# Macaron block: expert-choice feed-forward, differential attention, second expert-choice feed-forward

A Trainium2 kernel in Tile, and a series of changes to it. Each change is traced through the code, then its result is given.

All 8 batches of 512 tokens stay in SBUF as `x_sb`, and two `ffn` passes enclose one `attention` pass that walks 176 blocks, 11 for each batch and head-group phase. A block's scores, energies, exponentials, weighting, transposes and value products are spread over the tensor, vector, scalar and GpSimd engines and over several following blocks. Side work (norms, rope projections, values, output projections, and part of the second feed-forward during the last batch) is registered by `placer` at a block offset and a named slot, and `fill` issues a slot's entries in the order of registration. PSUM is eight tags `b0` to `b7` with one slot each; tiles taken from `MISC` alternate between `b6` and `b7`. Under `tc.manual_schedule()` each engine takes its instructions in the order of the code, and the semaphores come from the tiles' reads and writes and from the dependencies that `fill` adds for "pool".

## The inputs

The reference program's inputs, by name, type and shape:

~~~text
L0_attn_x: float32 [8, 512, 512]
L0_attn_Wq: float32 [512, 1024]
L0_attn_Wk: float32 [512, 256]
L0_attn_Wv: float32 [512, 128]
L0_attn_Wo: float32 [512, 512]
L0_attn_lq1: float32 [16, 32]
L0_attn_lq2: float32 [16, 32]
L0_attn_lk1: float32 [16, 32]
L0_attn_lk2: float32 [16, 32]
L0_attn_rms_w: float32 [32]
L0_ffn_router_w: float32 [512, 16]
L0_ffn_router_b: float32 [16]
L0_ffn_expert_w: float32 [512, 512]
L0_ffn_expert_b: float32 [512]
~~~

## The kernel

This version passes the check below. Parts that the changes do not touch are left out, as marked.

~~~python
from contextlib import ExitStack
from types import SimpleNamespace
import concourse.bass as bass
import concourse.tile as tile
from concourse import mybir
from concourse._compat import with_exitstack
from concourse.masks import make_identity
F32 = mybir.dt.float32
I32 = mybir.dt.int32
AF = mybir.ActivationFunctionType
ALU = mybir.AluOpType
AX = mybir.AxisListType
PSUM = bass.MemoryType.PSUM
P = 128
B, S, E = 8, 512, 512
NT = B * S // P
TPB = S // P
EC = E // P
H, KVH, D = 16, 4, 32
R = H // KVH
NEXP = 16
TOPK = B * S // NEXP
LAM_INIT = 0.8 - 0.6 * 1.0
LN_EPS = 1e-5
RMS_EPS = 1e-8
BIG = 1e30
C_COSQ, C_SINQ, C_COSK, C_SINK = 0, S, 2 * S, 3 * S
C_SWAP = 4 * S
C_BLK = C_SWAP + P
C_LOW = C_BLK + P
C_SEG = C_LOW + P
C_ALL = C_SEG + B
# ... lines 33 to 52 left out
):
# ... lines 54 to 56 left out
    keep = ctx.enter_context(tc.tile_pool(name="keep", bufs=1))
    x_sb = [keep.tile([P, TPB, E], F32, name=f"x{b}", tag=f"x{b}") for b in range(B)]
    rb_sb = keep.tile([P, NEXP], F32, name="rb_sb")
    nc.gpsimd.dma_start(rb_sb, router_b.partition_broadcast(P))
    cst = keep.tile([P, 2 * S], F32, name="cst")
    cosk, sink = cst[:, :S], cst[:, S:]
    ident = keep.tile([P, P], F32, name="ident")
    make_identity(nc, ident)
    mpos = keep.tile([P, S], F32, name="mpos")
    nc.gpsimd.memset(mpos, 0.0)
    nc.gpsimd.affine_select(
        out=mpos, in_=mpos, compare_op=ALU.is_ge, fill=BIG, base=S - P, pattern=[[-1, S]],
        channel_multiplier=1,
    )
    hsum = keep.tile([P, 32], F32, name="hsum")
    nc.gpsimd.memset(hsum, 1.0 / D)
    for base, mult in ((0, 1), (D - 1, -1)):
        nc.gpsimd.affine_select(
            out=hsum, in_=hsum, compare_op=ALU.is_ge, fill=0.0, base=base,
            pattern=[[-D * mult, 32]], channel_multiplier=mult,
        )
    idle = keep.tile([P, 1], F32, name="idle")
    nc.vector.tensor_reduce(
        idle, ident.rearrange("p (c k) -> p c k", c=4)[:, :, 4:], AX.XY, ALU.add
    )
    ln_eps = keep.tile([P, 1], F32, name="ln_eps")
    nc.gpsimd.memset(ln_eps, LN_EPS)
    sum4 = keep.tile([P, NEXP], F32, name="sum4")
    def pool(name, side):
        stack = ExitStack()
        p = stack.enter_context(tc.tile_pool(name=name, bufs=1, side=side, reuse_waits="tile"))
        return SimpleNamespace(tile=p.tile, close=stack.close)
    banks = ctx.enter_context(tc.tile_pool(name="ps", bufs=1, space=PSUM))
    turns = {}
    def bank(of, name, shape=(P, S)):
        n = turns[of] = turns.get(of, -1) + 1
        return banks.tile(list(shape), F32, name=name, tag=f"b{of[n % len(of)]}")
    MISC = (6, 7)
    PRE_UPDATES = {4: 2, 5: 1, 6: 1, 7: 1, 8: 1, 9: 1, 10: 1, 11: 2, 12: 2, 13: 3, 14: 3, 15: 3, 16: 3, 17: 4}
    PRE_PRODUCTS = {0: 4, 5: 3}
    EARLY = [
        ((0, 0, 1, 1), 1, (2, 2, 3, 3), (3, 3, 4, 4), 5, 8, (5, 6, 7, 8)),
        ((2, 2, 3, 3), 4, (5, 5, 6, 6), (6, 7, 7, 8), 9, 10, (9, 10, 11, 12)),
    ]
    DRAIN = (0, 0, 1, 1, 1, 1, 2, 2, 2, 2, 1, 1, 1)
    ctx.enter_context(tc.manual_schedule())
    tiny = ctx.enter_context(tc.tile_pool(name="tiny", bufs=2))
    wpool = pool("weights", "left")
    wq_sb = wpool.tile([P, EC, 2 * H * D], F32, name="wq_sb")
    wk_sb = wpool.tile([P, EC, 2 * KVH * D], F32, name="wk_sb")
    wv_sb = wpool.tile([P, EC, KVH * D], F32, name="wv_sb")
    wo_sb = keep.tile([P, 2, 2, E], F32, name="wo_sb")
    rms_sb = keep.tile([P, 1], F32, name="rms_sb")
    over = keep.tile([P, 2, 4, R], F32, name="over")
    nc.gpsimd.memset(over, -1.0)
    neglam = over.rearrange("p g (q a) r -> p (g q) a r", a=2)[:, :, 1, :]
    def load_weights():
# ... lines 114 to 127 left out
    lsum = [keep.tile([P, H], F32, name=f"lsum{n}", tag=f"lsum{n}") for n in range(2)]
    lqk = {}
    def lambda_load(n, a, c):
        def do(pool):
            lqk[n] = [pool.tile([P, H, D], F32, name=f"l{m}t{n}", tag=f"l{m}t") for m in "qk"]
            nc.sync.dma_start(lqk[n][0], a.partition_broadcast(P))
            nc.sync.dma_start(lqk[n][1], c.partition_broadcast(P))
        return do
    def lambda_products(n):
        return lambda pool: nc.gpsimd.tensor_mul(lqk[n][0], lqk[n][0], lqk[n][1])
    def lambda_sums(n):
        return lambda pool: nc.vector.tensor_reduce(lsum[n], lqk[n][0], AX.X, ALU.add)
    def lambda_exp(n):
        return lambda pool: nc.scalar.activation(lsum[n], lsum[n], AF.Exp)
    def lambda_end(wp):
        nc.gpsimd.tensor_sub(lsum[1], lsum[1], lsum[0])
        nc.gpsimd.tensor_scalar(
            neglam, lsum[1].rearrange("p (g r) -> p g r", r=R), -LAM_INIT, None, ALU.add
        )
    def scale_wo_rows(wp):
        nc.gpsimd.tensor_scalar(rms_sb, rms_sb, 1.0 - LAM_INIT, None, ALU.mult)
    def scale_wo(q):
        def do(wp):
            nc.gpsimd.tensor_scalar(
                wo_sb[:, q // 2, q % 2], wo_sb[:, q // 2, q % 2], rms_sb, None, ALU.mult
            )
        return do
# ... lines 155 to 163 left out
    def ffn(f):
        home, at = {}, {}
        buf, mvs, rstds, nmrs, xns, tps, lgps, lgT, lgs, held = ({} for _ in range(10))
        def new(kind, name, shape, dtype=F32, tag=None, **kw):
            return home[kind].tile(list(shape), dtype, name=f"{name}{f}", tag=tag or kind, **kw)
        def load():
            held["rwp"] = new("we", "rwp", [P, EC, 32], tag="rwp")
            nc.vector.memset(held["rwp"], 0.0)
            nc.sync.dma_start(
                held["rwp"][:, :, :NEXP], router_w.rearrange("(c p) n -> p c n", p=P)
            )
            held["we"] = new("we", "we", [P, EC, E])
            nc.sync.dma_start(held["we"], expert_w.rearrange("(c p) n -> p c n", p=P))
        def load_bias():
            held["eb"] = new("we", "eb", [P, E], tag="eb")
            nc.sync.dma_start(held["eb"], expert_b.partition_broadcast(P))
        def load_choice():
            held["sel"] = new("sel", "sel", [P, C_ALL - C_BLK])
            nc.sync.dma_start(held["sel"], consts[:, C_BLK:])
        def stats_tile(b, i):
            if i == 0:
                mvs[b] = tiny.tile([P, TPB, 2], F32, name=f"mv{f}_{b}", tag="mv")
            s6 = tiny.tile([P, 6], F32, name=f"s6{f}_{b}_{i}", tag="s6")
            nc.vector.bn_stats(s6, x_sb[b][:, i, :])
            nc.vector.bn_aggr(mvs[b][:, i, :], s6)
        def stats_root(b):
            rstds[b] = tiny.tile([P, TPB], F32, name=f"rstd{f}_{b}", tag="rstd", bufs=3)
            nc.scalar.activation(rstds[b], mvs[b][:, :, 1], AF.Ln, bias=ln_eps)
            nc.scalar.activation(rstds[b], rstds[b], AF.Exp, scale=-0.5)
        def stats_shift(b):
            nmrs[b] = tiny.tile([P, TPB], F32, name=f"nmr{f}_{b}", tag="nmr", bufs=3)
            nc.vector.scalar_tensor_tensor(
                nmrs[b], mvs[b][:, :, 0], -1.0, rstds[b], ALU.mult, ALU.mult
            )
        def stats(b):
            for i in range(TPB):
                stats_tile(b, i)
            stats_root(b)
            stats_shift(b)
        def normalise(b, tiles=range(TPB), engine=nc.gpsimd):
            first = None
            for i in tiles:
                xns[b, i] = new("xn", f"xn{b}_{i}_", [P, E], bufs=4)
                ins = engine.tensor_scalar(
                    xns[b, i], x_sb[b][:, i, :], rstds[b][:, i : i + 1], nmrs[b][:, i : i + 1],
                    ALU.mult, ALU.add,
                )
                first = first or ins
            return first
        def turn_pe(b, i):
            tps[b, i] = bank(at["tp"], f"tp{f}_{b}_{i}")
            xn = xns.pop((b, i))
            for c in range(EC):
                nc.tensor.transpose(
                    tps[b, i][:, c * P : (c + 1) * P], xn[:, c * P : (c + 1) * P], ident
                )
        def turn_put(b, i):
            if b not in buf:
                buf[b] = new(f"y{b}", f"y{b}_", [P, TPB, E])
            nc.scalar.copy(buf[b][:, i, :], tps.pop((b, i)))
        def turn(b, tiles):
            for i in tiles:
                turn_pe(b, i)
                turn_put(b, i)
        def logits_pe(b):
            lgps[b] = bank(at["lgp"], f"lgp{f}_{b}")
            xT = buf[b].rearrange("p i (c t) -> p c i t", c=EC)
            for c in range(EC):
                nc.tensor.matmul(
                    lgps[b][32 * c : 32 * (c + 1), :], held["rwp"][:, c, :], xT[:, c], start=True,
                    stop=True, tile_position=(0, 32 * c),
                )
        def logits_put(b):
            lgT[b] = new("lgT", f"lgT{b}_", [P, S], bufs=2)
            nc.scalar.copy(lgT[b], lgps.pop(b))
        def sums_pe(b):
            lgs[b] = bank(at["lg"], f"lg{f}_{b}", [P, TPB, NEXP])
            for i in range(TPB):
                nc.tensor.matmul(
                    lgs[b][:, i, :], lgT[b][:, i * P : (i + 1) * P], sum4, start=True, stop=True
                )
        def sums_put(b):
            if "l" not in held:
                held["l"] = new("l", "l", [P, B, TPB, NEXP])
            nc.vector.tensor_tensor(
                held["l"][:, b], lgs.pop(b), rb_sb.unsqueeze(1).to_broadcast([P, TPB, NEXP]),
                ALU.add,
            )
        products = [(b, i, c) for b in range(B) for i in range(TPB) for c in range(EC)]
        def product():
            b, i, c = products.pop(0)
            if c == 0:
                held["yps"] = bank(at["y"], f"yps{f}_{b}_{i}")
            nc.tensor.matmul(
                held["yps"], buf[b][:, i, c * P : (c + 1) * P], held["we"][:, c, :],
                start=(c == 0), stop=(c == EC - 1),
            )
            return (b, i, held["yps"]) if c == EC - 1 else None
        def product_put(b, i, yps):
            nc.scalar.copy(buf[b][:, i, :], yps)
        def product_bias(b, i):
            return nc.gpsimd.tensor_tensor(buf[b][:, i, :], buf[b][:, i, :], held["eb"], ALU.add)
        def expert(count):
            for _ in range(count):
                done = product() if products else None
                if done:
                    product_put(*done)
                    product_bias(*done[:2])
# ... lines 272 to 289 left out
        def arrive(b, soon=-1):
            def first():
                turn(b, (0, 1))
                if b > 0:
                    expert(2)
            def second():
                turn(b, (2, 3))
                ahead = 2 if b > soon else 1
                if b + ahead < B:
                    stats(b + ahead)
                if b + 1 < B:
                    normalise(b + 1)
                if b > 0:
                    expert(1)
            def third():
# ... lines 305 to 311 left out
                if b == 5:
                    softmax(0)
            return first, second, third
        def search(per_bit, behind):
            blk, low = held["sel"][:, :P], held["sel"][:, P : 2 * P]
            seg = held["sel"][:, C_SEG - C_BLK : C_SEG - C_BLK + B]
            softmax(1)
            expert(6)
            tp = bank(at["tp"], f"tps{f}", [P, TPB, P])
            for i in range(TPB):
                nc.tensor.transpose(
                    tp[:, i, :], held["pr"][:, i].rearrange("p b n -> p (b n)"), ident
                )
            expert(2)
            st = new("xn", "sT", [P, S], bufs=4)
            nc.vector.tensor_copy(st, tp.rearrange("p i t -> p (i t)"))
            thr = tiny.tile([P, 1], I32, name=f"thr{f}", tag="thr", bufs=1)
            nc.vector.memset(thr, 0)
            gt = new("xn", "gt", [P, S], bufs=4)
            for bit in range(29, -1, -1):
                cand = tiny.tile([P, 1], I32, name=f"cand{f}_{bit}", tag="cand")
                nc.vector.tensor_scalar(cand, thr, 1 << bit, None, ALU.bitwise_or)
                cnt = tiny.tile([P, 1], F32, name=f"cnt{f}_{bit}", tag="cnt")
                nc.vector.tensor_scalar(
                    gt, st, cand.bitcast(F32), None, ALU.is_ge, ALU.add, accum_out=cnt
                )
                tot = bank(at["tot"], f"tot{f}_{bit}", [P, 1])
                nc.tensor.matmul(tot, blk, cnt, start=True, stop=True)
                expert(per_bit[bit % len(per_bit)])
                ge = tiny.tile([P, 1], I32, name=f"ge{f}_{bit}", tag="ge")
                nc.vector.tensor_scalar(ge, tot, TOPK - 0.5, None, ALU.is_ge)
                nc.vector.scalar_tensor_tensor(
                    thr, ge, bit, thr, ALU.logical_shift_left, ALU.bitwise_or
                )
            tf = thr.bitcast(F32)
            cg = tiny.tile([P, 1], F32, name=f"cg{f}", tag="cg", bufs=1)
            ce = tiny.tile([P, 1], F32, name=f"ce{f}", tag="ce", bufs=1)
            eq = new("xn", "eq", [P, S], bufs=4)
            nc.vector.tensor_scalar(eq, st, tf, None, ALU.is_equal, ALU.add, accum_out=ce)
            nc.vector.tensor_scalar(gt, st, tf, None, ALU.is_gt, ALU.add, accum_out=cg)
            expert(behind[0])
            tot = bank(at["tot"], f"tote{f}", [P, 1])
            nc.tensor.matmul(tot, low, ce, start=True, stop=False)
            nc.tensor.matmul(tot, blk, cg, start=False, stop=True)
            expert(behind[1])
            rank = new("xn", "rank", [P, S], bufs=4)
            nc.vector.tensor_tensor_scan(rank, eq, eq, 0.0, ALU.add, ALU.max)
            nc.vector.tensor_tensor(rank, rank, eq, ALU.mult)
            nc.vector.scalar_tensor_tensor(gt, st, tf, st, ALU.is_ge, ALU.mult)
            need = tiny.tile([P, 1], F32, name=f"need{f}", tag="need", bufs=1)
            nc.vector.tensor_scalar(need, tot, -1.0, float(TOPK), ALU.mult, ALU.add)
            nc.vector.tensor_scalar(need, need, 0.0, None, ALU.max)
            nc.vector.scalar_tensor_tensor(gt, rank, need, gt, ALU.is_le, ALU.mult)
            cps = bank(at["tot"], f"cps{f}", [P, TPB, B])
            for i in range(TPB):
                nc.tensor.matmul(
                    cps[:, i, :], gt[:, i * P : (i + 1) * P], seg, start=True, stop=True
                )
            held["wt"] = tiny.tile([P, TPB, B], F32, name=f"wt{f}", tag="wt", bufs=1)
            nc.vector.tensor_scalar(held["wt"], cps, 0.5, None, ALU.mult)
        def update(b, i):
            nc.vector.scalar_tensor_tensor(
                x_sb[b][:, i, :], buf[b][:, i, :], held["wt"][:, i, b : b + 1],
                x_sb[b][:, i, :], ALU.mult, ALU.add,
            )
        return SimpleNamespace(**{n: v for n, v in locals().items() if n != "f"})
    def attention(f0, f1, home, first_end, projections_end, drain):
        QSCALE = -1.0 / float(D) ** 0.5
        def misc(name):
            return bank(MISC, name)
        def norm_steps(at, b, st):
            mv = tiny.tile([P, TPB, 2], F32, name=f"mv{b}", tag="a_mv", bufs=1)
            rstd = tiny.tile([P, TPB], F32, name=f"rstd{b}", tag="a_rstd", bufs=1)
            nmr = tiny.tile([P, TPB], F32, name=f"nmr{b}", tag="a_nmr", bufs=1)
            hs, ps = {}, {}
            def stats(i):
                s6 = tiny.tile([P, 6], F32, name=f"s6_{b}_{i}", tag="a_s6")
                nc.vector.bn_stats(s6, x_sb[b][:, i, :])
                nc.vector.bn_aggr(mv[:, i, :], s6)
            def scale():
                nc.scalar.activation(rstd, mv[:, :, 1], AF.Ln, bias=ln_eps)
                nc.scalar.activation(rstd, rstd, AF.Exp, scale=-0.5)
            def shift():
                nc.vector.scalar_tensor_tensor(
                    nmr, mv[:, :, 0], -1.0, rstd, ALU.mult, ALU.mult
                )
            def apply(i):
                where, tag = home["h"]
                hs[i] = where.tile([P, E], F32, name=f"h{b}_{i}", tag=tag, bufs=2)
                return nc.gpsimd.tensor_scalar(
                    hs[i], x_sb[b][:, i, :], rstd[:, i : i + 1], nmr[:, i : i + 1],
                    ALU.mult, ALU.add,
                )
            def turn(i):
                ps[i] = misc(f"htp{b}_{i}")
                for c in range(EC):
                    nc.tensor.transpose(
                        ps[i][:, c * P : (c + 1) * P], hs[i][:, c * P : (c + 1) * P], ident
                    )
            def put(i):
                if i == 0:
                    st["hT"] = home["hT"].tile([P, EC, S], F32, name=f"hT{b}", tag="hT")
                nc.scalar.copy(
                    st["hT"][:, :, i * P : (i + 1) * P],
                    ps[i].rearrange("p (c t) -> p c t", c=EC),
                )
            for i in range(TPB):
                at((0, 0, 3, 3)[i], "dve", lambda i=i: stats(i))
                at((6, 6, 8, 9)[i], "pool", lambda i=i: apply(i))
                at((7, 8, 10, 10)[i], "short", lambda i=i: turn(i))
                at((7, 8, 10, 10)[i], "act mid", lambda i=i: put(i))
            at(4, "act", scale)
            at(5, "mid", shift)
        def value_steps(at, o, b, st):
            t = {}
            def pe(h):
                if h == 0:
                    t["ps"] = misc(f"vps{b}")
                for i in (2 * h, 2 * h + 1):
                    for c in range(EC):
                        nc.tensor.matmul(
                            t["ps"][:, i * P : (i + 1) * P],
                            st["hT"][:, c, i * P : (i + 1) * P], wv_sb[:, c, :],
                            start=(c == 0), stop=(c == EC - 1),
                        )
            def act():
                st["v"] = home["v"].tile([P, TPB, KVH * D], F32, name=f"v{b}", tag="v", bufs=2)
                nc.scalar.copy(st["v"].rearrange("p i d -> p (i d)"), t["ps"])
            at(o, "long", lambda: pe(0))
            at(o, "long 2", lambda: pe(1))
            at(o + 1, "act first", act)
        def rope_steps(at, o, b, gp, n, st):
            name = f"r{b}_{gp}_{n}"
            c0 = gp * P if n == 0 else (gp * R + n - 1) * P
            w = wk_sb if n == 0 else wq_sb
            t = {}
            def pe(h):
                if h == 0:
                    t["ps"] = misc(f"{name}_ps")
                for c in (2 * h, 2 * h + 1):
                    nc.tensor.matmul(
                        t["ps"], w[:, c, c0 : c0 + P], st["hT"][:, c, :],
                        start=(c == 0), stop=(c == EC - 1),
                    )
            def dve():
                f = 1.0 if n == 0 else QSCALE
                out = home[f"kq{gp}"].tile([P, S], F32, name=name, tag=f"kq{gp}_{n}")
                st["kq"][gp][n] = out
                nc.vector.scalar_tensor_tensor(out, t["ps"], f, cosk, ALU.mult, ALU.mult)
                by = home["by"].tile([P, S], F32, name=f"{name}_by", tag="by", bufs=2)
                nc.vector.scalar_tensor_tensor(by, t["ps"], -f, sink, ALU.mult, ALU.mult)
                t["sw"] = home["sw"].tile([P, S], F32, name=f"{name}_sw", tag="sw", bufs=2)
                to = t["sw"].rearrange("(h two) t -> two h t", two=2)
                of = by.rearrange("(h two) t -> two h t", two=2)
                for two in range(2):
                    nc.sync.dma_start(to[two], of[1 - two])
            def pool():
                out = st["kq"][gp][n]
                return nc.gpsimd.tensor_add(out, out, t["sw"])
            at(o, "long", lambda: pe(0))
            at(o, "long 2", lambda: pe(1))
            at(o + 1, "mid", dve)
            at(o + 2, "pool", pool)
        def finish_steps(at, os, b, i, st):
            name = f"f{b}_{i}"
            t = {}
            def square():
                t["sq"] = home["sq"].tile([P, 4, P], F32, name=f"{name}_sq", tag="sq", bufs=2)
                t["u"] = tiny.tile([P, H], F32, name=f"{name}_u", tag="u")
                z2 = st["z2"][:, i * H : (i + 1) * H]
                nc.scalar.activation(t["sq"], st["aT"][i], AF.Square)
                nc.scalar.activation(t["u"], z2, AF.Square, scale=RMS_EPS**0.5)
            def sums():
                t["ss"] = misc(f"{name}_ss")
                for c in range(4):
                    nc.tensor.matmul(
                        t["ss"][32 * c : 32 * (c + 1), :P], hsum, t["sq"][:, c, :],
                        start=True, stop=False, tile_position=(0, 32 * c),
                    )
                for c in range(4):
                    nc.tensor.matmul(
                        t["ss"][32 * c : 32 * c + 4, :P], t["u"][:, 4 * c : 4 * c + 4], ident,
                        start=False, stop=True, tile_position=(0, 32 * c),
                    )
            def root():
                r = t["r"] = tiny.tile([P, P], F32, name=f"{name}_r", tag="r")
                nc.scalar.activation(r, t["ss"][:, :P], AF.Ln, bias=idle)
                nc.scalar.activation(r, r, AF.Exp, scale=-0.5)
            def turn():
                t["f"] = misc(f"{name}_f")
                for c in range(4):
                    for q in range(4):
                        nc.tensor.matmul(
                            t["f"][q * D : (q + 1) * D, c * P : (c + 1) * P],
                            ident[:, 32 * c + q : 32 * c + q + 1].to_broadcast([P, D]), t["r"],
                            start=True, stop=True, tile_position=(0, q * D),
                        )
            def norm():
                t["an"] = home["sq"].tile([P, 4, P], F32, name=f"{name}_an", tag="sq", bufs=2)
                nc.vector.tensor_tensor(
                    t["an"], st["aT"][i], t["f"].rearrange("p (c q) -> p c q", c=4), ALU.mult
                )
            def pe(h):
                if h == 0:
                    t["o"] = misc(f"{name}_o")
                for c in (2 * h, 2 * h + 1):
                    nc.tensor.matmul(
                        t["o"], t["an"][:, c, :], wo_sb[:, c // 2, c % 2, :],
                        start=(c == 0), stop=(c == 3),
                    )
            def residual():
                nc.vector.tensor_add(x_sb[b][:, i, :], x_sb[b][:, i, :], t["o"])
            o0, o1, o2, o3, o4 = os
            at(o0, "act", square)
            at(o1, "short", sums)
            at(o1, "act mid", root)
            at(o3, "short", turn)
            at(o3, "dve", norm)
            at(o4, "long", lambda: pe(0))
            at(o4, "long 2", lambda: pe(1))
            at(o4 + 1, "mid", residual)
        def scores(u):
            i, n = u["i"], u["n"]
            kq = u["st"]["kq"][u["gp"]]
            u["sc"] = [
                bank((j,), f"sc{u['id']}_{j}")
                for j in range(4)
            ]
            for r, head in enumerate(u["heads"]):
                for j in range(4):
                    nc.tensor.matmul(
                        u["sc"][j][:, r * n : (r + 1) * n],
                        kq[1 + head][j * D : (j + 1) * D, i * P : (i + 1) * P],
                        kq[0][j * D : (j + 1) * D, :n], start=True, stop=True,
                    )
        def energies(u, js):
            n, nr = u["n"], u["nr"]
            if js[0] == 0:
                u["e"] = home["e"].tile([P, 4, S], F32, name=f"e{u['id']}", tag="e", bufs=2)
                u["nb"] = tiny.tile([P, 4 * R], F32, name=f"nb{u['id']}", tag="nb", bufs=4)
                u["z"] = tiny.tile([P, 2, 4 * R], F32, name=f"z{u['id']}", tag="z", bufs=4)
            for j in js:
                for r in range(nr):
                    c = j * nr + r
                    nc.vector.tensor_tensor_reduce(
                        out=u["e"][:, j, r * n : (r + 1) * n],
                        in0=u["sc"][j][:, r * n : (r + 1) * n], in1=mpos[:, S - n :],
                        scale=1.0, scalar=3e38, op0=ALU.add, op1=ALU.min,
                        accum_out=u["nb"][:, c : c + 1],
                    )
        def exps(u):
            n, nr = u["n"], u["nr"]
            for j in range(4):
                for r in range(nr):
                    c = j * nr + r
                    e = u["e"][:, j, r * n : (r + 1) * n]
                    nc.scalar.activation(
                        e, e, AF.Exp, bias=u["nb"][:, c : c + 1], scale=-1.0,
                        accum_out=u["z"][:, 0, c : c + 1],
                    )
        def factors(u):
            nr, h = u["nr"], u["heads"]
            z1 = u["z"][:, 1, : 4 * nr]
            nc.vector.reciprocal(z1, u["z"][:, 0, : 4 * nr])
            z1 = z1.rearrange("p (j r) -> p j r", j=4)
            nc.gpsimd.tensor_tensor(
                z1, z1, over[:, u["gp"], :, h[0] : h[-1] + 1 : 2 if nr == 2 else 1], ALU.mult
            )
        def weigh(u):
            n, nr = u["n"], u["nr"]
            if nr == R:
                z = u["z"][:, :, : 4 * nr].rearrange("p k (q a r) -> p k q a r", q=2, a=2)
                fac = tiny.tile([P, 2, R], F32, name=f"fac{u['id']}", tag="fac")
                nc.gpsimd.tensor_tensor(fac, z[:, 1, :, 1, :], z[:, 0, :, 0, :], ALU.mult)
                for par in range(2):
                    e = u["e"][:, 2 * par + 1, :].rearrange("p (r n) -> p r n", r=nr)
                    nc.gpsimd.tensor_tensor(
                        e, e, fac[:, par, :].unsqueeze(2).to_broadcast([P, R, n]), ALU.mult
                    )
            else:
                for par in range(2):
                    j = 2 * par + 1
                    for r in range(nr):
                        c = j * nr + r
                        e = u["e"][:, j, r * n : (r + 1) * n]
                        nc.gpsimd.tensor_scalar(
                            e, e, u["z"][:, 1, c : c + 1], u["z"][:, 0, c - nr : c - nr + 1],
                            ALU.mult, ALU.mult,
                        )
            ed = u["e"].rearrange("p (q a) s -> p q a s", a=2)[:, :, 1, : nr * n]
            ed = ed.rearrange("p q (r n) -> p q r n", r=nr)[:, :, :, n - P :]
            for e in (ed[:, :, 0],) if nr == 1 else (ed[:, 0], ed[:, 1]):
                nc.gpsimd.affine_select(
                    out=e, in_=e, compare_op=ALU.is_ge, fill=-BIG, base=0,
                    pattern=[[0, max(nr, 2)], [-1, P]], channel_multiplier=1,
                )
        def difference(u):
            n, nr = u["n"], u["nr"]
            u["t"] = home["t"].tile([P, 2, S], F32, name=f"t{u['id']}", tag="t", bufs=3)
            u["nm"] = tiny.tile([P, 2, R], F32, name=f"nm{u['id']}", tag="nm", bufs=4)
# ... lines 612 to 620 left out
        def exps2(u):
            n, nr, gp, i = u["n"], u["nr"], u["gp"], u["i"]
            z2 = u["st"]["z2"]
            for par in range(2):
                for r, rr in enumerate(u["heads"]):
                    col = i * H + (gp * 2 + rr % 2) * 4 + par * 2 + rr // 2
                    t = u["t"][:, par, r * n : (r + 1) * n]
                    nc.scalar.activation(
                        t, t, AF.Exp, bias=u["nm"][:, par, r : r + 1], scale=-1.0,
                        accum_out=z2[:, col : col + 1],
                    )
        def turn_pe(u):
            n, nr, i = u["n"], u["nr"], u["i"]
            if u["first"]:
                u["unit"]["eT"] = home["eT"].tile(
# ... lines 636 to 650 left out
        def turn_copy(u, par):
            nr, i = u["nr"], u["i"]
            w0 = 0 if u["first"] else nr
            o = u["unit"]["eT"][:, par, :, w0 : w0 + nr, :]
            s = u["tp"][par][:, : (i + 1) * nr * P].rearrange(
                "p (c r t) -> p c r t", c=i + 1, r=nr
            )
            if par == 0:
                nc.vector.tensor_copy(o, s)
            else:
                nc.scalar.copy(o, s)
        def values_pe(u):
# ... lines 663 to 666 left out
            for c in range(i + 1):
                for par in range(2):
                    g = 2 * gp + par
                    for rh in range(2):
                        p0 = (2 * par + rh) * D
                        nc.tensor.matmul(
# ... lines 673 to 675 left out
                            ),
                            start=(c == 0), stop=(c == i), tile_position=(0, p0),
                        )
        def values_out(u):
            gp, i, w = u["gp"], u["i"], u["width"] // 2
            c0 = 2 * gp + u["heads"][0] % 2
            if c0 == 0:
                u["st"]["aT"][i] = home["aT"].tile(
                    [P, 4, P], F32, name=f"aT{u['id']}", tag=f"aT{i}"
                )
            nc.vector.tensor_copy(
                u["st"]["aT"][i][:, c0 : c0 + w, :].rearrange("p r t -> p (r t)"),
                u["av"][:, : w * P],
            )
        slots = {}
        def placer(k0):
            return lambda o, slot, fn: slots.setdefault((k0 + o, slot), []).append(fn)
        def fill(k, slot, after=None):
            if slot == "act mid":
                fill(k, "act first")
            for fn in slots.pop((k, slot), ()):
                first = fn()
                if after is not None:
                    tc.add_manual_dep(
                        first.ins, after.ins.name,
                        mybir.DependencyInfo(
                            mybir.DependencyClass.Sync, mybir.DependencyReason.DATA
                        ),
                        reason="order",
                    )
        def new_batch():
            return dict(kq=[{}, {}], aT={})
        blocks = []
        starts = []
        for b in range(B):
            for gp in range(2):
                starts.append(len(blocks))
                for i in range(TPB):
                    for unit in (
                        [[(0, 1, 2, 3)]], [[(0, 2)], [(1, 3)]], [[(0,), (2,)], [(1,), (3,)]],
                    )[min(i, 2)]:
                        info = {}
                        for heads in unit:
                            blocks.append(dict(
                                id=f"{b}_{gp}_{i}_{heads[0]}", b=b, gp=gp, i=i,
                                n=(i + 1) * P, nr=len(heads), heads=heads, unit=info,
                                width=len(heads) * len(unit), first=heads is unit[0],
                                last=heads is unit[-1],
                            ))
        K = len(blocks)
        starts.append(K)
        sts = {}
        def plan(ph):
            b, gp = divmod(ph, 2)
            at = placer(starts[ph])
            if gp == 0:
                if b < B:
                    for n, o in enumerate((0, 0, 1, 2, 3)):
                        rope_steps(at, o, b, 1, n, sts[b])
                    if b + 1 < B:
                        sts[b + 1] = new_batch()
                        norm_steps(at, b + 1, sts[b + 1])
                if b > 0:
                    finish_steps(at, (0, 1, 2, 4, 5), b - 1, 2, sts[b - 1])
                    finish_steps(at, (3, 5, 5, 7, 8), b - 1, 3, sts[b - 1])
            else:
                if b + 1 < B:
                    for n, o in enumerate((0, 0, 1, 2, 4)):
                        rope_steps(at, o, b + 1, 0, n, sts[b + 1])
                    value_steps(at, 2, b + 1, sts[b + 1])
                finish_steps(at, (4, 5, 5, 7, 9), b, 0, sts[b])
                finish_steps(at, (6, 7, 8, 9, 10), b, 1, sts[b])
                if b == B - 1:
                    for n, os in enumerate(EARLY):
                        early_steps(at, n, *os)
        def early_steps(at, b, o_stats, o_root, o_norm, o_turn, o_logits, o_sums, o_prod):
            done = {}
            for i in range(TPB):
                at(o_stats[i], "dve", lambda i=i: f1.stats_tile(b, i))
                at(o_norm[i], "pool", lambda i=i: f1.normalise(b, (i,)))
                at(o_turn[i], "short", lambda i=i: f1.turn_pe(b, i))
                at(o_turn[i], "act mid", lambda i=i: f1.turn_put(b, i))
                def products(i=i):
                    done[i] = [f1.product() for c in range(EC)][-1]
                at(o_prod[i], "long", products)
                at(o_prod[i] + 1, "act first", lambda i=i: f1.product_put(*done[i]))
                at(o_prod[i] + 1, "pool", lambda i=i: f1.product_bias(b, i))
            at(o_root, "act", lambda: f1.stats_root(b))
            at(o_root + 1, "mid", lambda: f1.stats_shift(b))
            at(o_logits, "short", lambda: f1.logits_pe(b))
            at(o_logits, "act mid", lambda: f1.logits_put(b))
            at(o_sums, "short", lambda: f1.sums_pe(b))
            at(o_sums, "dve", lambda: f1.sums_put(b))
        sts[0] = new_batch()
        order = ("short", "long", "long 2", "act mid", "mid", "dve", "act", "pool")
        pre = placer(-20)
        norm_steps(pre, 0, sts[0])
        for n in range(R + 1):
            rope_steps(pre, 12 + n, 0, 0, n, sts[0])
        updates = [(b, i) for b in range(1, B) for i in range(TPB)]
        def update_some(count):
            for _ in range(min(count, len(updates))):
                f0.update(*updates.pop(0))
        for o, count in PRE_UPDATES.items():
            pre(o, "dve", lambda count=count: update_some(count))
        for o, count in PRE_PRODUCTS.items():
            pre(o, "short", lambda count=count: f0.expert(count))
        for k in range(-20, -2):
            for slot in order:
                fill(k, slot)
        assert not updates and not f0.products
        first_end()
        value_steps(placer(-2), 0, 0, sts[0])
        for k in (-2, -1):
            for slot in order:
                fill(k, slot)
        PLACES = (1, 0, 1, 2, 2, 0, 0, 0, 0, 0, 2, 0, 0, 0, 1, 0, 0, 0, 0, 0, 0, 0)
        def scores_next(k):
            if k + 1 < K:
                blocks[k + 1]["st"] = sts[blocks[k + 1]["b"]]
                scores(blocks[k + 1])
        for k in range(K + 13):
            u = blocks[k] if k < K else None
            u1, uE, u2, u3 = (blocks[k - d] if 0 <= k - d < K else None for d in (1, 2, 3, 4))
            if k in starts:
                ph = starts.index(k)
                if ph == 2 * B - 1:
                    projections_end()
                plan(ph)
                if ph < 2 * B and ph % 2 == 0:
                    sts[ph // 2]["z2"] = tiny.tile(
                        [P, TPB * H], F32, name=f"z2_{ph // 2}", tag="z2"
                    )
            if u is not None:
                u["st"] = sts[u["b"]]
            if k == 0:
                scores(u)
            if u2 is not None:
                turn_pe(u2)
            if u3 is not None and u3["last"]:
                values_pe(u3)
            fill(k, "short")
            if u1 is not None:
                factors(u1)
                weigh(u1)
            if u is not None:
                energies(u, (0,))
            if u is not None:
                energies(u, (1, 2, 3))
            place = PLACES[k % len(PLACES)]
            if place == 0:
                scores_next(k)
            if uE is not None:
                exps2(uE)
            if u is not None:
                exps(u)
            fill(k, "act mid")
            fill(k, "mid")
            if u2 is not None:
                turn_copy(u2, 0)
            if u2 is not None:
                turn_copy(u2, 1)
            fill(k, "long")
            if place == 1:
                scores_next(k)
            fill(k, "long 2")
            if place == 2:
                scores_next(k)
            if u3 is not None and u3["last"]:
                values_out(u3)
            fill(k, "dve")
            if u1 is not None:
                difference(u1)
            fill(k, "act")
            fill(k, "pool", after=u1 and u1["diff"])
            if k >= K:
                drain(k - K)
        assert not slots, list(slots)
    f0, f1 = ffn(0), ffn(1)
    Y = [f"y{b}" for b in range(B)]
    SMALL = ("xn", "lgT", "l", "mx", "pr")
    CHOICE = ("sel",)
    first_y, first_b, first_s = (
        pool("first_y", "right"), pool("first_b", "right"), pool("first_s", "left")
    )
    f0.home.update(dict.fromkeys([*Y[1:], "we"], first_y), y0=first_b)
    f0.home.update(dict.fromkeys(SMALL + CHOICE, first_s))
    f0.at.update(tp=(0, 1), y=(2, 3, 4), lgp=(5,), lg=(6,), tot=(7,))
    nc.scalar.preload_act_table_set("natural_log_exp_and_others")
# ... lines 865 to 872 left out
    load_weights()
    nc.gpsimd.tensor_copy(sum4, ident[:, :NEXP])
    for j in range(1, 4):
        nc.gpsimd.tensor_tensor(sum4, sum4, ident[:, 32 * j : 32 * j + NEXP], ALU.add)
# ... lines 877 to 894 left out
    def first_end():
        first_y.close()
        opened["out"], opened["blocks"] = pool("out", "right"), pool("blocks", "right")
        home.update(aT=opened["out"], sq=opened["out"], h=(opened["out"], "sq"))
        home.update(dict.fromkeys(("kq1", "v", "e", "t", "eT"), opened["blocks"]))
    def projections_end():
        proj.close()
        wpool.close()
        opened["early"] = pool("early", "left")
        f1.home.update(dict.fromkeys([*Y[:3], "we", *SMALL], opened["early"]))
        f1.at.update(tp=MISC, y=MISC, lgp=MISC, lg=MISC)
        f1.load()
        f1.load_bias()
    def blocks_end():
        opened["blocks"].close()
        opened["late"] = pool("late", "right")
        f1.home.update(dict.fromkeys([*Y[3:], *CHOICE], opened["late"]))
        f1.load_choice()
# ... lines 913 to 947 left out
_OUT = ((B, S, E), "float32")
# ... lines 949 to 965 left out
def kernel(**inputs):
# ... lines 967 to 991 left out
    args = [
        nc.dram_tensor(n, v.shape, mybir.dt.from_np(v.dtype), kind="ExternalInput").ap()
        for n, v in arrays.items()
    ]
    args.append(
        nc.dram_tensor("out_dram", _OUT[0], mybir.dt.from_np(np.dtype(_OUT[1])), kind="ExternalOutput").ap()
# ... lines 998 to 1003 left out
~~~

## The check

Each version is built for the chip and then run in the instruction-level simulator with its race detector on. The run must end, and the outputs must be finite and agree with the reference within bounds. A version can fail by a data race (a PSUM bank conflict among them), a semaphore race, a deadlock, NaN or inf, wrong values, a read of memory that it has not written, or a refusal by the build. The simulator fills memory that was never written with NaN and refuses most reads of bytes that still belong to an earlier tile. Tile gives a tile its slot at its first write; tiles of one tag take their slots in the order in which the code first writes them, while other ready work may be reordered; a deadlock over slots is found when the kernel is built.

## Change 1, to the kernel above

~~~diff
--- before.py
+++ after.py
@@ -468,8 +468,7 @@
             def pool():
                 out = st["kq"][gp][n]
                 return nc.gpsimd.tensor_add(out, out, t["sw"])
-            at(o, "long", lambda: pe(0))
-            at(o, "long 2", lambda: pe(1))
+            at(o, "long", lambda: (pe(0), pe(1)))
             at(o + 1, "mid", dve)
             at(o + 2, "pool", pool)
         def finish_steps(at, os, b, i, st):
~~~

The change issues all four accumulating matmuls of each rope projection in the "long" slot, where two were issued in "long" and two in "long 2". Two things are to be checked: whether each `t["ps"]` in `rope_steps` holds its complete sum when `dve` reads it, and whether the two `MISC` banks are still released before the next `misc` tile in turn needs them.

`pe(h)` runs `c in (2 * h, 2 * h + 1)`, so the tuple issues c = 0, 1, 2, 3 into one [P, S] F32 tile of 2,048 bytes per partition, a whole bank, with `start=(c == 0)` and `stop=(c == EC - 1)`. `dve` reads that tile in "mid" of the next block, so its wait covers all four writes. The Trainium skill, page "TensorE: Matmul & The Clock Gate", has matmuls end in program order. The sum is complete.

`misc` is called at h == 0, still in "long", so the turn of banks 6 and 7 is unchanged. With offsets (0, 0, 1, 2, 3) and b > 0, n = 0 and 1 hold both banks. The `av` tile that `values_pe` issues ahead of "short" in block 1 takes the first and `t["ss"]` in "short" the second, both freed by `dve` in "mid" of block 1; ahead of that stand `factors` and `energies(u)`, whose scores were issued one block earlier. n = 2 follows `values_out` of block 1, n = 3 follows `root` in "act mid" of block 1, n = 4 follows "mid" of block 3. In a second phase n = 3 and `vps` in "long" of block 2 follow `values_out` of block 1 and "mid" of block 2, and n = 4 follows `values_out` of block 3. No release stands behind a matmul of the tile that wants its bank.

Verdict: it passes the check.

Result: the version passed the check.

## Change 2, on top of change 1

~~~diff
--- before.py
+++ after.py
@@ -95,8 +95,8 @@
     PRE_UPDATES = {4: 2, 5: 1, 6: 1, 7: 1, 8: 1, 9: 1, 10: 1, 11: 2, 12: 2, 13: 3, 14: 3, 15: 3, 16: 3, 17: 4}
     PRE_PRODUCTS = {0: 4, 5: 3}
     EARLY = [
-        ((0, 0, 1, 1), 1, (2, 2, 3, 3), (3, 3, 4, 4), 5, 8, (5, 6, 7, 8)),
-        ((2, 2, 3, 3), 4, (5, 5, 6, 6), (6, 7, 7, 8), 9, 10, (9, 10, 11, 12)),
+        ((0, 0, 1, 1), 1, (2, 2, 3, 3), (3, 3, 4, 4), 5, 6, (5, 6, 7, 8)),
+        ((2, 2, 3, 3), 4, (5, 5, 6, 6), (6, 7, 7, 8), 9, 10, (9, 10, 11, 11)),
     ]
     DRAIN = (0, 0, 1, 1, 1, 1, 2, 2, 2, 2, 1, 1, 1)
     ctx.enter_context(tc.manual_schedule())
@@ -417,7 +417,7 @@
                 )
             for i in range(TPB):
                 at((0, 0, 3, 3)[i], "dve", lambda i=i: stats(i))
-                at((6, 6, 8, 9)[i], "pool", lambda i=i: apply(i))
+                at((6, 7, 8, 9)[i], "pool", lambda i=i: apply(i))
                 at((7, 8, 10, 10)[i], "short", lambda i=i: turn(i))
                 at((7, 8, 10, 10)[i], "act mid", lambda i=i: put(i))
             at(4, "act", scale)
@@ -437,8 +437,7 @@
             def act():
                 st["v"] = home["v"].tile([P, TPB, KVH * D], F32, name=f"v{b}", tag="v", bufs=2)
                 nc.scalar.copy(st["v"].rearrange("p i d -> p (i d)"), t["ps"])
-            at(o, "long", lambda: pe(0))
-            at(o, "long 2", lambda: pe(1))
+            at(o, "long", lambda: (pe(0), pe(1)))
             at(o + 1, "act first", act)
         def rope_steps(at, o, b, gp, n, st):
             name = f"r{b}_{gp}_{n}"
@@ -526,8 +525,7 @@
             at(o1, "act mid", root)
             at(o3, "short", turn)
             at(o3, "dve", norm)
-            at(o4, "long", lambda: pe(0))
-            at(o4, "long 2", lambda: pe(1))
+            at(o4, "long", lambda: (pe(0), pe(1)))
             at(o4 + 1, "mid", residual)
         def scores(u):
             i, n = u["i"], u["n"]
@@ -735,8 +733,8 @@
                         sts[b + 1] = new_batch()
                         norm_steps(at, b + 1, sts[b + 1])
                 if b > 0:
-                    finish_steps(at, (0, 1, 2, 4, 5), b - 1, 2, sts[b - 1])
-                    finish_steps(at, (3, 5, 5, 7, 8), b - 1, 3, sts[b - 1])
+                    finish_steps(at, (0, 1, 1, 4, 5), b - 1, 2, sts[b - 1])
+                    finish_steps(at, (3, 5, 6, 7, 8), b - 1, 3, sts[b - 1])
             else:
                 if b + 1 < B:
                     for n, o in enumerate((0, 0, 1, 2, 4)):
@@ -766,7 +764,7 @@
             at(o_sums, "short", lambda: f1.sums_pe(b))
             at(o_sums, "dve", lambda: f1.sums_put(b))
         sts[0] = new_batch()
-        order = ("short", "long", "long 2", "act mid", "mid", "dve", "act", "pool")
+        order = ("short", "long", "act mid", "mid", "dve", "act", "pool")
         pre = placer(-20)
         norm_steps(pre, 0, sts[0])
         for n in range(R + 1):
@@ -788,11 +786,6 @@
         for k in (-2, -1):
             for slot in order:
                 fill(k, slot)
-        PLACES = (1, 0, 1, 2, 2, 0, 0, 0, 0, 0, 2, 0, 0, 0, 1, 0, 0, 0, 0, 0, 0, 0)
-        def scores_next(k):
-            if k + 1 < K:
-                blocks[k + 1]["st"] = sts[blocks[k + 1]["b"]]
-                scores(blocks[k + 1])
         for k in range(K + 13):
             u = blocks[k] if k < K else None
             u1, uE, u2, u3 = (blocks[k - d] if 0 <= k - d < K else None for d in (1, 2, 3, 4))
@@ -821,9 +814,9 @@
                 energies(u, (0,))
             if u is not None:
                 energies(u, (1, 2, 3))
-            place = PLACES[k % len(PLACES)]
-            if place == 0:
-                scores_next(k)
+            if k + 1 < K:
+                blocks[k + 1]["st"] = sts[blocks[k + 1]["b"]]
+                scores(blocks[k + 1])
             if uE is not None:
                 exps2(uE)
             if u is not None:
@@ -835,11 +828,6 @@
             if u2 is not None:
                 turn_copy(u2, 1)
             fill(k, "long")
-            if place == 1:
-                scores_next(k)
-            fill(k, "long 2")
-            if place == 2:
-                scores_next(k)
             if u3 is not None and u3["last"]:
                 values_out(u3)
             fill(k, "dve")
~~~

The change issues each value, output and next-score matmul group in one fixed place, drops "long 2" and `PLACES`, and shifts offsets in `EARLY`, `norm_steps` and `finish_steps`. Two things are to be checked: whether every `MISC` bank is released without waiting on work queued behind its next tile, and whether the `h`, `sq` and `an` tiles sharing tag "sq" get their two slots without a circular wait.

In the last batch's second phase, "long" of block 6 issues `yps` into the bank of `lg`, freed by `sums_put` in "dve" of 6, ahead of which the vector queue holds nothing that waits for that "long"; "short" of 7 issues `t["f"]` (tile 0), `t["ss"]` (tile 1) and two `tp` tiles. With two banks, `t["ss"]` needs the bank of `yps`, freed by `product_put` in "act first" of 7. The second `tp` needs that of `t["ss"]`, freed by `root`, registered in "act mid" before both `turn_put` calls. The first `tp` needs that of `t["f"]`, freed by `norm` in "dve"; ahead of it `energies` and `turn_copy` read matmuls issued before "short". In block 11 the two `yps` follow `residual` in "mid" and `product_put` in "act first". No release stands behind its next tile.

Tag "sq" in a first phase is written by `sq` (blocks 0, 3), `an` (4), h0 (6), `an` (7 "dve"), h1 (7 "pool"), h2 (8), h3 (9). The reads end at "short" 1, "short" 5, "long" 5, "short" 7, "long" 8, "short" 8 and "short" 10 twice. Each write finds one of two slots freed earlier in the code; h1 follows `turn(0)`. Second phases write at 4, 6, 7, 9, freed by 5, 7, 9, 10.

Verdict: it passes the check.

Result: the version passed the check.

## Change 3, on top of change 1

~~~diff
--- before.py
+++ after.py
@@ -417,7 +417,7 @@
                 )
             for i in range(TPB):
                 at((0, 0, 3, 3)[i], "dve", lambda i=i: stats(i))
-                at((6, 6, 8, 9)[i], "pool", lambda i=i: apply(i))
+                at((6, 7, 8, 9)[i], "pool", lambda i=i: apply(i))
                 at((7, 8, 10, 10)[i], "short", lambda i=i: turn(i))
                 at((7, 8, 10, 10)[i], "act mid", lambda i=i: put(i))
             at(4, "act", scale)
@@ -437,9 +437,8 @@
             def act():
                 st["v"] = home["v"].tile([P, TPB, KVH * D], F32, name=f"v{b}", tag="v", bufs=2)
                 nc.scalar.copy(st["v"].rearrange("p i d -> p (i d)"), t["ps"])
-            at(o, "long", lambda: pe(0))
-            at(o, "long 2", lambda: pe(1))
-            at(o + 1, "act first", act)
+            at(o, "long", lambda: (pe(0), pe(1)))
+            at(o + 1, "act mid", act)
         def rope_steps(at, o, b, gp, n, st):
             name = f"r{b}_{gp}_{n}"
             c0 = gp * P if n == 0 else (gp * R + n - 1) * P
@@ -468,7 +467,8 @@
             def pool():
                 out = st["kq"][gp][n]
                 return nc.gpsimd.tensor_add(out, out, t["sw"])
-            at(o, "long", lambda: (pe(0), pe(1)))
+            at(o, "long", lambda: pe(0))
+            at(o, "long 2", lambda: pe(1))
             at(o + 1, "mid", dve)
             at(o + 2, "pool", pool)
         def finish_steps(at, os, b, i, st):
~~~

The change issues the value matmuls whole in "long", splits the rope matmuls over "long" and "long 2" again, moves the `v` copy to "act mid", and applies the second norm tile one block later. Two things are to be checked: whether the `vps` bank is released before any entry ahead of its copy depends on it, and whether `apply(1)` gets its "sq" slot and finishes before `turn(1)` reads it.

In a batch's second phase "long" of block 2 issues c = 0 and 1 of rope n = 3, then the 16 matmuls of `vps`. By turn `vps` takes the bank of n = 2, freed by `dve` in "mid" of block 2; the rope matmuls left to "long 2" belong to the other bank. The copy runs in "act mid" of block 3. `root` uses that slot at 5 and 7, `put` belongs to first phases, and `early_steps` is placed only for `b == B - 1`, which has no `value_steps`. The copy is therefore alone in its slot. n = 4 takes the bank of n = 3, after the `av` tile of block 3, and the `av` tile that `values_pe` issues in block 4 takes that of `vps`, one block after the copy.

`apply(1)` now writes in "pool" of block 7 of a first phase. The two "sq" slots then hold `an` of tile 3, written in "dve" of 7, and h0, whose last read is `turn(0)` in "short" of 7. h1 takes the slot of h0. `turn(1)` stands in "short" of block 8, behind that write, and waits for it as a read of `hs[1]`. h2 in "pool" of 8 comes after `turn(1)`, so every wait points backwards.

Verdict: it passes the check.

Result: the version passed the check.

## Change 4, on top of change 2

~~~diff
--- before.py
+++ after.py
@@ -755,7 +755,7 @@
                 def products(i=i):
                     done[i] = [f1.product() for c in range(EC)][-1]
                 at(o_prod[i], "long", products)
-                at(o_prod[i] + 1, "act first", lambda i=i: f1.product_put(*done[i]))
+                at(o_prod[i] + 1, "act mid", lambda i=i: f1.product_put(*done[i]))
                 at(o_prod[i] + 1, "pool", lambda i=i: f1.product_bias(b, i))
             at(o_root, "act", lambda: f1.stats_root(b))
             at(o_root + 1, "mid", lambda: f1.stats_shift(b))
@@ -841,7 +841,7 @@
     f0, f1 = ffn(0), ffn(1)
     Y = [f"y{b}" for b in range(B)]
     SMALL = ("xn", "lgT", "l", "mx", "pr")
-    CHOICE = ("sel",)
+    CHOICE = ("st", "gt", "eq", "rank", "sel")
     first_y, first_b, first_s = (
         pool("first_y", "right"), pool("first_b", "right"), pool("first_s", "left")
     )
~~~

The change moves the early `product_put` calls from "act first" to "act mid" and adds four names to `CHOICE`. Two things are to be checked: whether each `product_put` frees its `MISC` bank without standing behind an "act mid" entry that needs that bank's next tile, and whether every tile that `search` requests still comes from an open pool with room for it.

In the last batch's second phase, "long" of block 6 fills `yps` for batch 0, tile 1, by `o_prod` (5, 6, 7, 8). "short" of block 7 then issues `t["f"]` of attention tile 0 (o3 = 7) and `t["ss"]` of tile 1 (o1 = 7). `MISC` alternates two tags with one slot each, so `t["ss"]` needs the slot two turns back, the one `yps` holds.

The reader of `yps` is `product_put`, now in "act mid" of block 7. `plan` calls `finish_steps` before `early_steps`, so that slot lists `root` first and `product_put` after it. `root` waits for the matmuls of `sums`. `sums` waits for the one slot of its tag. The slot waits for `product_put`, which is behind `root` on the same scalar queue. Nothing else reads `yps`, so the circle is closed.

The names added to `CHOICE` are only further keys of `f0.home` and `f1.home`. `search` still asks for `sT`, `gt`, `eq` and `rank` under kind "xn", so no tile, pool or byte changes there. The build stops with the tensor engine held at `sums`.

Verdict: it deadlocks.

Result: the version deadlocked.

~~~text
DeadlockException: Deadlock detected!
Tile f7_1_ss_14640 (needed by I-14641, InstMatmult from kernel.py::485) is waiting for a slot of tag 'b7' of pool 'ps' (bufs=1); all of that tag's slots are held by yps1_0_1_14594.
If the tiles on a line above must be live at the same time, raise bufs= for their tag or give some of them another tag.
  line 986, in kernel: with tile.TileContext(nc) as tc:
~~~

## Change 5, to the kernel above

This one passes the check and is taken as given; a later change starts from it.

~~~diff
--- before.py
+++ after.py
@@ -736,8 +736,8 @@
                         sts[b + 1] = new_batch()
                         norm_steps(at, b + 1, sts[b + 1])
                 if b > 0:
-                    finish_steps(at, (0, 1, 2, 4, 5), b - 1, 2, sts[b - 1])
-                    finish_steps(at, (3, 5, 5, 7, 8), b - 1, 3, sts[b - 1])
+                    finish_steps(at, (0, 1, 1, 4, 5), b - 1, 2, sts[b - 1])
+                    finish_steps(at, (3, 5, 6, 7, 8), b - 1, 3, sts[b - 1])
             else:
                 if b + 1 < B:
                     for n, o in enumerate((0, 0, 1, 2, 4)):
~~~

## Change 6, on top of change 5

~~~diff
--- before.py
+++ after.py
@@ -437,8 +437,7 @@
             def act():
                 st["v"] = home["v"].tile([P, TPB, KVH * D], F32, name=f"v{b}", tag="v", bufs=2)
                 nc.scalar.copy(st["v"].rearrange("p i d -> p (i d)"), t["ps"])
-            at(o, "long", lambda: pe(0))
-            at(o, "long 2", lambda: pe(1))
+            at(o, "long", lambda: (pe(0), pe(1)))
             at(o + 1, "act first", act)
         def rope_steps(at, o, b, gp, n, st):
             name = f"r{b}_{gp}_{n}"
@@ -468,8 +467,7 @@
             def pool():
                 out = st["kq"][gp][n]
                 return nc.gpsimd.tensor_add(out, out, t["sw"])
-            at(o, "long", lambda: pe(0))
-            at(o, "long 2", lambda: pe(1))
+            at(o, "long", lambda: (pe(0), pe(1)))
             at(o + 1, "mid", dve)
             at(o + 2, "pool", pool)
         def finish_steps(at, os, b, i, st):
~~~

The change issues the value and rope matmul groups whole in "long", while the output projection in `finish_steps` stays split over "long" and "long 2". Two things are to be checked: whether no `misc` tile in "long" waits for a bank whose release depends on matmuls in "long 2", and whether `vps` and each rope `t["ps"]` are complete when `act` and `dve` read them.

"long 2" now holds only `pe(1)` of the output projection, at offsets 5 and 8 of first phases and 9 and 10 of second ones. "long" takes at most two `misc` tiles in a block: ropes at (0, 0, 1, 2, 3) or (0, 0, 1, 2, 4), the value tile at 2, one output tile or one product elsewhere, and one of each at 9 and 10 of the last batch. With two banks in turn, a tile in "long" thus reuses the bank of a tile issued before that "long". Rope 0 of a first phase with b > 0 reuses the bank of the `av` tile of block 10, freed by `values_out` of that block, and rope 1 reuses that of the second `t["o"]`, whose "long 2" matmuls lie in an earlier block and whose `residual` call stands in "mid" of the new block 0. No wait in "long" needs its own block's "long 2".

`vps` gets four groups of four matmuls one after another; a later `start` clears bits but no data (the Trainium skill, "PSUM — Partial Sum Buffer"), so finished columns keep their sums. Each rope tile gets c = 0 to 3. `act` and `dve` read in "act first" and "mid" of block o + 1, after every write in block o.

Verdict: it passes the check.

Result: the version passed the check.

## Change 7, on top of change 2

~~~diff
--- before.py
+++ after.py
@@ -522,7 +522,7 @@
             o0, o1, o2, o3, o4 = os
             at(o0, "act", square)
             at(o1, "short", sums)
-            at(o1, "act mid", root)
+            at(o1, "act", root)
             at(o3, "short", turn)
             at(o3, "dve", norm)
             at(o4, "long", lambda: (pe(0), pe(1)))
~~~

The change moves `root` in `finish_steps` from the "act mid" slot to the later "act" slot of the same block. Two things are to be checked: whether `root` releases the bank of `t["ss"]` without standing behind an "act mid" entry that needs that bank's next tile, and whether `t["r"]` is written before `turn` reads it at `o3`.

In the last batch's second phase, "short" of block 7 issues four `MISC` tiles in the order of registration: `t["f"]` of attention tile 0 (o3 = 7), `t["ss"]` of tile 1 (o1 = 7), then `tp` for tiles 1 and 2 of batch 1, by `o_turn` (6, 7, 7, 8). The two tags have one slot each, so the second `tp` needs the slot of `t["ss"]`.

`root` is the reader that frees `t["ss"]`, and it now stands in "act". `fill(k, "act mid")` comes earlier in the block and issues `turn_put(1, 1)` and `turn_put(1, 2)` on the same scalar queue, which the Trainium skill ("PSUM — Partial Sum Buffer") calls strict FIFO. `turn_put(1, 2)` waits for the transposes into the second `tp`. Those wait for the slot of `t["ss"]`. The slot waits for `root`, queued behind `turn_put(1, 2)`. The circle is closed.

As for `t["r"]`, the pairs of o1 and o3 are (1, 4), (5, 7), (5, 7) and (7, 9). Its write precedes `turn` by at least two blocks, so that order is sound; the slot circle alone stops the build.

Verdict: it deadlocks.

Result: the version deadlocked.

~~~text
DeadlockException: Deadlock detected!
Tile tp1_1_2_14654 (needed by I-14655, InstMatmult from kernel.py::217) is waiting for a slot of tag 'b7' of pool 'ps' (bufs=1); all of that tag's slots are held by f7_1_ss_14640.
If the tiles on a line above must be live at the same time, raise bufs= for their tag or give some of them another tag.
  line 986, in kernel: with tile.TileContext(nc) as tc:
~~~
